# A change to a kernel

A Trainium2 kernel in raw Bass. Each change is traced through the code before it is run; then its result is given, and at the end why.

## The inputs

From the reference program:

~~~python
kernel_name = 'mk_adj_preln_d2_adj_r2_1968fb'
_drawn_inputs = setup_inputs
def setup_inputs(seed: int=0):
    np.random.seed(seed)
    _w = jnp.asarray
    def _rec_inputs():
        import jax
        import jax.numpy as jnp
        _gk = jax.random.key(seed)
        x = -0.0005207 + 1.001 * jax.random.normal(jax.random.fold_in(_gk, 1), (8192, 128), jnp.float32)
        _a = jax.random.bernoulli(jax.random.fold_in(_gk, 2), 0.000976562, (8192, 8192))
        adj = _a.astype(jnp.int32)
        return (x, adj)
    x, adj = _rec_inputs()
    def _L0_gnn_setup():
        import jax, jax.numpy as jnp
        import numpy as np
        N, D = (4096, 128)
        NEG_BIG = -9000000000000000.0
        key = jax.random.key(seed)
        k1, k2, k3 = jax.random.split(key, 3)
        h = jax.random.normal(k1, (N, D), dtype=jnp.float32)
        adj = jax.random.randint(k2, (N, N), 0, 2, dtype=jnp.int32)
        bound = np.sqrt(6.0 / (2 * D + 1)).astype(np.float32)
        a = jax.random.uniform(k3, (2 * D, 1), dtype=jnp.float32, minval=-bound, maxval=bound)
        return {'h': h, 'adj': adj, 'a': a}
    _L0_gnn_all = _L0_gnn_setup()
    _L0_gnn_in = {k: v for k, v in _L0_gnn_all.items() if k in ('a',)}
    del _L0_gnn_all
    def _L1_gnn_setup():
        import jax, jax.numpy as jnp
        import numpy as np
        N = 4096
        IN_F = 128
        OUT_F = 128
        key = jax.random.key(seed)
        k_v, k_adj, k1, k2, k3, kb = jax.random.split(key, 6)
        stdv = 1.0 / np.sqrt(OUT_F)
        V = jax.random.normal(k_v, (N, IN_F), dtype=jnp.float32)
        adj = jax.random.randint(k_adj, (N, N), 0, 4, dtype=jnp.int32)
        w1 = jax.random.uniform(k1, (IN_F, OUT_F), jnp.float32, -stdv, stdv)
        w2 = jax.random.uniform(k2, (IN_F, OUT_F), jnp.float32, -stdv, stdv)
        w3 = jax.random.uniform(k3, (IN_F, OUT_F), jnp.float32, -stdv, stdv)
        bias = jax.random.uniform(kb, (OUT_F,), jnp.float32, -stdv, stdv)
        return {'V': V, 'adj': adj, 'w1': w1, 'w2': w2, 'w3': w3, 'bias': bias}
    _L1_gnn_all = _L1_gnn_setup()
    _L1_gnn_in = {k: v for k, v in _L1_gnn_all.items() if k in ('w1', 'w2', 'w3', 'bias')}
    del _L1_gnn_all
    return {'x': x, 'adj': adj, 'L0_gnn_a': _L0_gnn_in['a'], 'L1_gnn_w1': _L1_gnn_in['w1'], 'L1_gnn_w2': _L1_gnn_in['w2'], 'L1_gnn_w3': _L1_gnn_in['w3'], 'L1_gnn_bias': _L1_gnn_in['bias']}
def setup_inputs(seed=0):
    import zlib
    import numpy as np
    out = dict(_drawn_inputs(seed))
    spreads = {}
    factors = {}
    for name, (base, spread) in spreads.items():
        noise = np.random.default_rng([zlib.crc32(name.encode()), seed]).standard_normal(out[name].shape)
        drawn = base * np.exp(spread * noise) if base else spread * noise
        out[name] = jnp.asarray(drawn.astype(out[name].dtype))
    for name, factor in factors.items():
        out[name] = (out[name] * factor).astype(out[name].dtype)
    return out
~~~

## The kernel

This version passes the check below. Parts that the changes do not touch are left out, as marked.

~~~python
import itertools
from contextlib import ExitStack
import concourse.bass as bass
from concourse import mybir
P = 128
N = 8192
D = 128
NT = N // P
WB = 1024
NB = N // WB
TB = WB // P
GT = 4
NG = NT // GT
GW = GT * WB
NPAIR = NT // 2
MP = NB * NG // 2
D1 = D + 1
CH = 4
NCH = NT // CH
LC = 8
H = NB // 2
KC = LC // CH
NLC = NT // LC
BY_DVE = (3, 6, 9, 14, 15)
BY_PE = [k for k in range(NCH) if k not in BY_DVE]
NPE = len(BY_PE)
PARTS = [slice(0, 2), slice(2, 4), slice(4, LC)] + [slice(g * LC, (g + 1) * LC) for g in range(1, NLC)]
PE_RUNS = [(0, 2), (4, 5), (7, 8), (10, 12), (13, 13)]
NEASED = 14
DVE_ORDER = [("stats", 0), ("stats", 1), ("stats", 2), ("stats", 3), ("dot", 3), ("stats", 4), ("stats", 5), ("dot", 6),
             ("stats", 6), ("dot", 9), ("stats", 7)]
EPS = 1e-5
SLOPE = 0.01
SPREAD = 8.0
SCALE = 4096.0
LIFT = 16.0
MARK = 2.0 ** -9
MARK_BYTE = 1.0
OTHER_BITS = -0x01010102
TOP_BITS = -(1 << 13)
UNIT = 2 * WB
UB = NT // 2
NU = NB * UB
KEPT = 36
FLIGHT = 12
AGAIN_AT = 4
PART_AT = 28
MASKS = 3
PART = 3
LOW = -3.0e38
F32 = mybir.dt.float32
F16 = mybir.dt.float16
BF16 = mybir.dt.bfloat16
F8 = mybir.dt.float8e4
U8 = mybir.dt.uint8
I32 = mybir.dt.int32
ALU = mybir.AluOpType
ACT = mybir.ActivationFunctionType
AX = mybir.AxisListType.X
def unit_order(i):
    old = TB // 2 * i
    if i == 1:
        at = [19, 23, 27, 31]
    else:
        at = [UB - 1 - (old - 1 - k) * UB // old for k in range(old)]
    early, late = iter(range(old)), iter(range(old, UB))
    return [next(early) if pos in at else next(late) for pos in range(UB)]
UNITS = [(i, pos, p) for i in range(NB) for pos, p in enumerate(unit_order(i))]
AT = {(i, p): n for n, (i, pos, p) in enumerate(UNITS)}
def direct(n):
    i, pos, p = UNITS[n]
    return p < TB // 2 * i
DIRECT_TO = list(itertools.accumulate(int(direct(n)) for n in range(NU)))
STORED_TO = [sum(1 for m in range(n % FLIGHT, n + 1, FLIGHT) if not direct(m)) for n in range(NU)]
class Phase:
    def __init__(self, nc, name):
        self.nc, self.name, self.ctx = nc, name, ExitStack()
    def __enter__(self):
        self.ctx.__enter__()
        return self
    def __exit__(self, *a):
        return self.ctx.__exit__(*a)
    def sb(self, name, shape, dt=F32):
        return self.ctx.enter_context(self.nc.sbuf_tensor(f"{self.name}_{name}", shape, dt))
    def ps(self, name, shape, dt=F32):
        return self.ctx.enter_context(self.nc.psum_tensor(f"{self.name}_{name}", shape, dt))
    def sem(self, name):
        return self.ctx.enter_context(self.nc.semaphore(f"{self.name}_{name}"))
    def pool_dma_sem(self, name):
        return self.nc.alloc_semaphore(f"{self.name}_{name}")
def constants(nc, ph):
    ident = ph.sb("ident", [P, P])
    ones = ph.sb("ones", [P, P])
    cleared, made, filled = ph.sem("cleared"), ph.sem("made"), ph.sem("filled")
    with nc.Block() as block:
        @block.gpsimd
        def _(pool):
            nc.gpsimd.memset(ident[:, :], 0.0).then_inc(cleared, 1)
            pool.wait_ge(cleared, 1)
            nc.gpsimd.affine_select(out=ident[:, :], in_=ident[:, :], compare_op=ALU.not_equal, fill=1.0,
                                    base=0, pattern=[[-1, P]], channel_multiplier=1).then_inc(made, 1)
            pool.wait_ge(made, 1)
        @block.vector
        def _(dve):
            nc.vector.memset(ones[:, :], 1.0).then_inc(filled, 1)
            dve.wait_ge(filled, 1)
    return ident, ones
def normalise(nc, ph, block, src, h, on_pe, act_step, dve_step, dve_first=None, src_out=None, sp_last=None,
              LAG=3):
    stats = ph.sb("stats", [P, NT, nc.vector.BN_STATS_DIM])
    mv = ph.sb("mv", [P, NT, 2])
    var, std, rstd, shift = (ph.sb(n, [P, NT]) for n in ("var", "std", "rstd", "shift"))
    loaded = [ph.sem(f"loaded{c}") for c in range(NLC)]
    counted, averaged, biased, rooted, inverted, shifted, normed = (
        ph.sem(n) for n in ("counted", "averaged", "biased", "rooted", "inverted", "shifted", "normed"))
    tiles = src.rearrange("(t p) d -> p t d", p=P)
    def span(c):
        return slice(c * LC, (c + 1) * LC)
    @block.sync
    def _(sp):
        for c in range(NLC):
            if src_out is not None and c == NLC - 1:
                sp.wait_ge(src_out, NB * 16)
            sp.dma_start(h[:, span(c), 0:D], tiles[:, span(c), :]).then_inc(loaded[c], 16)
        if sp_last is not None:
            sp_last(sp)
# ... lines 127 to 167 left out
    def _(pe):
        on_pe(pe, normed)
def scores_phase(nc, name, ident, ones, x, a2, h, h1c, h2c, mean_h, h1b=None):
    with Phase(nc, name) as ph:
# ... lines 172 to 185 left out
        with nc.Block() as block:
            def on_pe(pe, normed):
                pe.wait_ge(a_wide, 3)
                for k in range(NCH + 1):
# ... lines 190 to 198 left out
                    if k >= 1:
# ... lines 200 to 210 left out
                        if h1b is not None:
                            nc.tensor.matmul(pB[:, c % 2, :], a1w[:, :], hT[:, c % 2, :],
                                             start=True, stop=True).then_inc(spread, 1)
                pe.wait_ge(totalled, NLC)
                for t in range(LC):
# ... lines 216 to 218 left out
            def act_step(act, k):
                if k < NCH:
                    act.wait_ge(turned, k + 1)
                    if k >= 2:
                        act.wait_ge(spread if h1b is not None else projected, k - 1)
                    nc.scalar.activation(hT[:, k % 2, :], pT[:, k % 2, :], ACT.Copy).then_inc(hT_ready, 1)
# ... lines 225 to 260 left out
def general_maxima(nc, ident, ones, adjG, h1c, h2c, mb):
    with Phase(nc, "mx") as ph:
# ... lines 263 to 278 left out
        with nc.Block() as block:
            @block.sync
            def _(sp):
                for b in range(2):
                    sp.sem_inc(adj_used[b], 1)
                with sp.Fori(0, NB) as i:
                    with sp.Fori(0, NG) as g:
                        for j in range(GT):
                            q, b = g * 2 + j // 2, j % 2
                            sp.wait_ge(adj_used[b], i * NPAIR + q + 1)
                            sp.dma_start(adj[:, b, :], adjG[bass.ds(i * NG + g, 1), :, j, :].squeeze(0)
                                         ).then_inc(adj_in[b], 16)
# ... lines 291 to 322 left out
            def _(pe):
# ... lines 324 to 332 left out
                with pe.Fori(0, NPAIR) as q:
                    for b in range(2):
                        pe.wait_ge(diag_ready[b], q + 1)
                        pe.wait_ge(row_out[b], q + 1)
                        nc.tensor.matmul(pD[:, b, 0:P], ones[:, :], diag[:, b, :], start=True,
                                         stop=True).then_inc(diag_used[b], 1)
            @block.scalar
            def _(act):
                with act.Fori(0, NPAIR) as q:
                    for b in range(2):
                        act.wait_ge(diag_used[b], q + 2)
                        nc.scalar.activation(mb[:, bass.ds((q * 2 + b) * P, P)], pD[:, b, 0:P],
                                             ACT.Copy).then_inc(row_out[b], 1)
def general_attention(nc, x, adjG, h, h2c, h1b, mb, mean_h, x1):
    with Phase(nc, "at") as ph:
# ... lines 348 to 368 left out
        FIN = 7
# ... lines 370 to 373 left out
            def _(sp):
                for b in range(2):
                    sp.sem_inc(p_ready[b], 1)
                with sp.Fori(0, NB) as i:
                    with sp.Fori(0, NG) as g:
                        for j in range(GT):
                            q, b = g * 2 + j // 2, j % 2
                            sp.wait_ge(p_ready[b], i * NPAIR + q + 1)
                            sp.dma_start(adj[:, b, :], adjG[bass.ds(i * NG + g, 1), :, j, :].squeeze(0)
                                         ).then_inc(adj_in[b], 16)
# ... lines 384 to 451 left out
                def step(i, q, b, first):
                    pe.wait_ge(p_ready[b], i * NPAIR + q + 2)
                    for t in range(TB):
                        last = nc.tensor.matmul(acc[:, t, 0:D1], pw[:, b, t * P:(t + 1) * P],
                                                h[:, bass.ds(q * 2 + b, 1), :].squeeze(1), start=first, stop=False,
                                                skip_group_check=True)
                    last.then_inc(p_used[b], 1)
# ... lines 459 to 466 left out
def values_phase(nc, ident, x1, ws, h, vw):
    K = len(ws)
    with Phase(nc, "va") as ph:
# ... lines 470 to 476 left out
        with nc.Block() as block:
            def on_pe(pe, normed):
                pe.wait_ge(w_in, 16 * K)
                for k in range(NCH + 1):
# ... lines 481 to 488 left out
                    if k >= 1:
                        c = k - 1
                        pe.wait_ge(hT_ready, c + 1)
                        for t in range(CH):
                            if c >= 1:
                                pe.wait_ge(taken, (c - 1) * CH + t + 1)
                            nc.tensor.matmul(pV[:, t, 0:K * D], hT[:, c % 2, t * P:(t + 1) * P],
                                             wt[:, :, :].rearrange("p k d -> p (k d)"),
                                             start=True, stop=True).then_inc(projected, 1)
            def act_step(act, k):
                if k < NCH:
                    act.wait_ge(turned, k + 1)
                    if k >= 2:
                        act.wait_ge(projected, (k - 1) * CH)
                    nc.scalar.activation(hT[:, k % 2, :], pT[:, k % 2, :], ACT.Copy).then_inc(hT_ready, 1)
            def dve_step(dve, k):
                if k < NCH:
                    for n in range(k * CH, (k + 1) * CH):
                        dve.wait_ge(projected, n + 1)
                        nc.vector.tensor_copy(vw[:, n, :, :].rearrange("p k d -> p (k d)"),
                                              pV[:, n % CH, 0:K * D]).then_inc(taken, 1)
                else:
                    dve.wait_ge(taken, NT)
            @block.gpsimd
            def _(pool):
                for k in range(K):
                    pool.dma_start(wt[:, k, :], ws[k]).then_inc(w_in, 16)
            normalise(nc, ph, block, x1, h, on_pe, act_step, dve_step)
def general_kinds(nc, adjG, vw, x1, bias, out):
    K = 3
    with Phase(nc, "ki") as ph:
# ... lines 520 to 529 left out
        FIN = 2
        x1t = x1.rearrange("(i t p) d -> i p t d", p=P, t=TB)
        ot = out.rearrange("(i t p) d -> i p t d", p=P, t=TB)
        with nc.Block() as block:
            @block.sync
            def _(sp):
                for b in range(2):
                    sp.sem_inc(m_ready[b], 1)
                sp.dma_start(brow[:, :], bias.partition_broadcast(P)).then_inc(b_in, 16)
                with sp.Fori(0, NB) as i:
                    with sp.Fori(0, NG) as g:
                        for j in range(GT):
                            q, b = g * 2 + j // 2, j % 2
                            sp.wait_ge(m_ready[b], (i * NPAIR + q) * K + 1)
                            sp.dma_start(adj[:, b, :], adjG[bass.ds(i * NG + g, 1), :, j, :].squeeze(0)
                                         ).then_inc(adj_in[b], 16)
            @block.scalar
            def _(act):
                act.sem_inc(fin, 1)
                with act.Fori(0, NB) as i:
                    act.wait_ge(fin, i * FIN + 1)
                    act.dma_start(xin[:, :, :], x1t[bass.ds(i, 1), :, :, :].squeeze(0)).then_inc(x_in, 16)
                    act.wait_ge(fin, (i + 1) * FIN + 1)
                    act.dma_start(ot[bass.ds(i, 1), :, :, :].squeeze(0), res[:, :, :]).then_inc(x_out, 16)
                    act.wait_ge(x_out, (i + 1) * 16)
# ... lines 555 to 576 left out
            def _(pe):
                def step(i, q, b, first):
                    pe.wait_ge(m_ready[b], (i * NPAIR + q + 1) * K + 1)
                    for t in range(TB):
                        for k in range(K):
                            last = nc.tensor.matmul(acc[:, t, 0:D], mask[:, b, k, t * P:(t + 1) * P],
                                                    vw[:, bass.ds(q * 2 + b, 1), k, :].squeeze(1),
                                                    start=(first and k == 0), stop=False, skip_group_check=True)
                    last.then_inc(m_used[b], 1)
                with pe.Fori(0, NB) as i:
                    pe.wait_ge(fin, i * FIN + 1)
                    step(i, 0, 0, True)
                    step(i, 0, 1, False)
                    with pe.Fori(1, NPAIR) as q:
# ... lines 591 to 609 left out
LOADS = ([(1, g, list(range(H, g // 2 + 1))) for g in range(NG // 2, NG)] +
         [(0, g, list(range(0, min(g // 2 + 1, H)))) for g in range(NG)])
PAIRS = [(0, 1), (6, 7), (2, 5), (3, 4)]
CHUNKS = [(k, c) for k in range(H) for c in range(2)]
SLOTS = 4
LOADED_TO = [sum(len(LOADS[e][2]) for e in range(f % SLOTS, f + 1, SLOTS)) for f in range(len(LOADS))]
CHECKED_TO = list(itertools.accumulate(len(each) for s, g, each in LOADS))
USED_TO = [sum(1 for e in range(f % SLOTS, f + 1, SLOTS) if LOADS[e][1] < NG - 1) for f in range(len(LOADS))]
LEAD = 5
def pairs_of(factors):
    return factors[:, :].rearrange("p (t k d) -> p t k d", t=NT, k=2)
def fast_layers(nc, ident, x, adjG, a2, a_rows, w1, bias, a8d, rise_row, part_row, x1, out, bad):
    FIN, WEIGH, NCK = 2 * TB, 5, len(CHUNKS)
    NDIRECT = DIRECT_TO[NU - 1]
    with Phase(nc, "fp") as ph:
        spread_ok = ph.sb("spread_ok", [P, 1])
        mean_h = ph.sb("mean_h", [P, D])
        factors = ph.sb("ef", [P, NT * 2 * D1], F16)
        rise = ph.sb("rise", [P, 2, WB])
        a8 = ph.sb("a8", [P, KEPT, UNIT], F8)
        both = ph.sb("both", [P, MASKS, 2, WB, 2], F16)
        values = ph.sb("values", [P, NT * D1])
        h = values[:, :].rearrange("p (t d) -> p t d", d=D1)
        vw = values[:, 0:NT * D].bitcast(F16).rearrange("p (t k d) -> p t k d", k=2, d=D)
        xin, tmp = ph.sb("xin", [P, TB, D]), ph.sb("tmp", [P, TB, D])
        part = ph.sb("part", [D, 2, 512])
# ... lines 636 to 642 left out
        big, power, inverse, scale, unscale = (
            ph.sb(n, [P, 1]) for n in ("big", "power", "inverse", "scale", "unscale"))
        bcol, clean, odd, nok, worst = (ph.sb(n, [P, 1]) for n in ("bcol", "clean", "odd", "nok", "worst"))
        stats0, mv0 = ph.sb("stats0", [P, NT, nc.vector.BN_STATS_DIM]), ph.sb("mv0", [P, NT, 2])
        var0, std0, rstd0, away = (ph.sb(n, [P, NT]) for n in ("var0", "std0", "rstd0", "away"))
        hc = ph.sb("hc", [P, 2, NT])
        h1c, h2c = hc[:, 0, :], hc[:, 1, :]
        raw = ph.sb("raw", [P, 2, NT])
        nh2, srise, off, src, srcs = (ph.sb(n, [P, NT]) for n in ("nh2", "srise", "off", "src", "srcs"))
        grown, lifted, head = (ph.sb(n, [P, 2, NT]) for n in ("grown", "lifted", "head"))
        pair = ph.sb("pair", [P, 2, NT, 2], F16)
        ranks = pair[:, :, :, :].rearrange("p k t s -> p k (t s)").bitcast(F32)
        row = ph.sb("row", [NT, P])
        aw, ones = ph.sb("aw", [D, 2]), ph.sb("ones", [1, P])
        back, backs = ph.sb("back", [P, NT]), ph.sb("backs", [P, NT, 2], F16)
        mean_col = ph.sb("mean_col", [D, 1])
        most, top0, width, warm = (ph.sb(n, [P, 1]) for n in ("most", "top0", "width", "warm"))
        rowmax = ph.sb("rowmax", [1, 1])
        bank = ph.ps("bank", [P, 8, 512])
        def slots(name, n):
            return [ph.sem(f"{name}{b}") for b in range(n)]
        def named(*names):
            return [ph.sem(n) for n in names]
        a8_out = slots("a8_out", FLIGHT)
        adj_in = [ph.pool_dma_sem(f"adj_in{b}") for b in range(FLIGHT)]
        masks_ready, masks_used, direct_done, checked = named(
            "masks_ready", "masks_used", "direct_done", "checked")
        weighed, fin, part_out, unseen = named("weighed", "fin", "part_out", "unseen")
        counted, averaged, biased, rooted, inverted, shifted, normed = named(
            "counted", "averaged", "biased", "rooted", "inverted", "shifted", "normed")
        turned, hT_ready, projected, upper, lower = named("turned", "hT_ready", "projected", "upper", "lower")
        ended, topped, scaled, scaled0 = named("ended", "topped", "scaled", "scaled0")
        go, act_step, dve_step, pe_step, sp_step, pool_step = named(
            "go", "act_step", "dve_step", "pe_step", "sp_step", "pool_step")
        made, loaded = ph.sem("made"), slots("loaded", NLC)
        counted0, averaged0, centred0, biased0, rooted0, inverted0, columned, eased, eased_late = named(
            "counted0", "averaged0", "centred0", "biased0", "rooted0", "inverted0", "columned", "eased", "eased_late")
        multiplied, dotted, turned0, hT_ready0, scored, taken, wide_one, half_ready, mean_out = named(
            "multiplied", "dotted", "turned0", "hT_ready0", "scored", "taken", "wide_one", "half_ready", "mean_out")
        backed, meant = named("backed", "meant")
        ended0, crossed, spread, topped0, bounded, exped, paired, risen, rise_out, rowed, rowed_out, warmed = named(
            "ended0", "crossed", "spread", "topped0", "bounded", "exped", "paired", "risen", "rise_out", "rowed",
            "rowed_out", "warmed")
        weighted, headed, tailed = named("weighted", "headed", "tailed")
        a_in, across_in = ph.pool_dma_sem("a_in"), ph.sem("across_in")
        a8_in, used = slots("a8_in", SLOTS), slots("used", SLOTS)
        summed_up, moved, flipped, summed, stored, judged, reduced = named(
            "summed_up", "moved", "flipped", "summed", "stored", "judged", "reduced")
        x_in, x_out, rise_in, part_kept = named("x_in", "x_out", "rise_in", "part_kept")
        w_in, b_in, rows_in, part_in = (ph.pool_dma_sem(n) for n in ("w_in", "b_in", "rows_in", "part_in"))
        xt = x.rearrange("(i t p) d -> i p t d", p=P, t=TB)
        x1t = x1.rearrange("(i t p) d -> i p t d", p=P, t=TB)
        x1h = x1.rearrange("(s c t p) d -> s p c t d", p=P, t=4, s=2)
        ot = out.rearrange("(s c t p) d -> s p c t d", p=P, t=4, s=2)
        ef = pairs_of(factors)
        tiles = x.rearrange("(t p) d -> p t d", p=P)
        across = rise[:, 1, 0:2 * D].rearrange("p (k d) -> p k d", k=2)
        product = tmp[:, :, :].rearrange("p (k t) d -> p k t d", k=2)
        flat = rise_row.rearrange("t p -> (t p)")
        spare = factors[:, :].bitcast(F32)
        oT = spare[:, 0:NCK * 512].rearrange("p (c w) -> p c w", c=NCK)
        rows = spare[:, NCK * 512:2 * NCK * 512].rearrange("p (c t d) -> p c t d", c=NCK, t=4)
# ... lines 705 to 709 left out
        def in_by(n):
            return 16 * (n // FLIGHT + 1)
        def acc(i, t):
            return bank[:, 3 * (i % 2) + t // PART, t % PART * D1:(t % PART + 1) * D1]
        def side(i, k):
            return bank[:, 3 * (i % 2) + k, :]
        def near(half):
            return bank[:, 6 + half, :]
        def span(c):
            return slice(c * LC, (c + 1) * LC)
        def chunk(c):
            return bank[:, PAIRS[c // 2][c % 2], :]
        with nc.Block() as block:
            @block.sync
# ... lines 724 to 767 left out
            def _(act):
                def partial(i):
                    act.wait_ge(direct_done, DIRECT_TO[(i + 1) * UB - 1])
                    act.wait_ge(scaled, 5)
                    if i == 1:
                        act.wait_ge(b_in, 16)
                    else:
                        act.wait_ge(part_kept, 16 * (i - 1))
                    act.sem_inc(act_step, 1)
                    for half in range(2):
                        nc.scalar.activation(part[:, half, :], near(half), ACT.Identity, bias=bcol[:, 0:1],
                                             scale=unscale[:, 0:1]).then_inc(part_out, 1)
                def root(i):
                    act.wait_ge(biased, i + 1)
                    nc.scalar.activation(std[:, :], var[:, :], ACT.Sqrt).then_inc(rooted, 1)
                def norm(i):
                    act.wait_ge(shifted, i + 1)
                    if i:
                        act.wait_ge(turned, i * 2)
                    act.sem_inc(act_step, 1)
                    for t in range(TB):
                        nc.scalar.activation(tmp[:, t, :], xin[:, t, :], ACT.Relu, bias=shift[:, t:t + 1],
                                             scale=rstd[:, t:t + 1]).then_inc(normed, 1)
                def copy(i):
                    if i:
                        act.wait_ge(projected, i * 2)
                    for k in range(2):
                        act.wait_ge(turned, i * 2 + k + 1)
                        nc.scalar.activation(hT[:, k, :], side(i, k), ACT.Copy).then_inc(hT_ready, 1)
                def heads(i):
                    act.wait_ge(scaled, 5)
                    act.wait_ge(tailed, len(PARTS))
                    for k in range(2):
                        act.wait_ge(projected, i * 2 + k + 1)
                        at = i * TB + k * CH
                        nc.scalar.activation(vw[:, at:at + CH, 0, :], side(i, k).rearrange("p (t d) -> p t d", d=D),
                                             ACT.Copy, scale=scale[:, 0:1]).then_inc(upper, 1)
                def weigh_values(q):
                    act.wait_ge(scaled0, 1)
                    for t in range(PARTS[q].start, PARTS[q].stop):
                        nc.scalar.activation(ef[:, t, 0, :], h[:, t, :], ACT.Copy, scale=srcs[:, t:t + 1]
                                             ).then_inc(headed, 1)
                        nc.scalar.activation(h[:, t, :], h[:, t, :], ACT.Copy, scale=srcs[:, t:t + 1]
                                             ).then_inc(weighted, 1)
                def fetch(i):
                    if i:
                        act.wait_ge(normed, i * TB)
                        act.wait_ge(x_out, i * 16)
                    act.sem_inc(act_step, 1)
                    act.dma_start(xin[:, :, :], xt[i]).then_inc(x_in, 16)
                def rise_for(i):
                    if i > 1:
                        act.wait_ge(masks_ready, 2 * UB * (i - 1) + 1)
                    else:
                        act.wait_ge(rowed_out, 16)
                    act.sem_inc(act_step, 1)
                    act.dma_start(rise[:, i % 2, :], flat[i * WB:(i + 1) * WB].partition_broadcast(P)
                                  ).then_inc(rise_in, 16)
                def keep_rows(i):
                    act.wait_ge(fin, (i + 1) * FIN)
                    act.sem_inc(act_step, 1)
                    act.dma_start(x1t[i], xin[:, :, :]).then_inc(x_out, 16)
                def keep_part(i):
                    act.wait_ge(part_out, 2 * i)
                    act.sem_inc(act_step, 1)
                    act.dma_start(part_row[i], part[:, :, :]).then_inc(part_kept, 16)
                def transfer(k):
                    m = BY_PE.index(k)
                    act.wait_ge(turned0, m + 1)
                    if m >= 2:
                        act.wait_ge(scored, m - 1)
                    nc.scalar.activation(hT[:, m % 2, :], bank[:, m % 2, :], ACT.Copy).then_inc(hT_ready0, 1)
                act.dma_start(rise[:, 1, 0:2 * D], a_rows.partition_broadcast(P)).then_inc(across_in, 16)
                act.wait_ge(warmed, 1)
# ... lines 842 to 950 left out
            def _(dve):
# ... lines 952 to 975 left out
                def check(n):
                    if DIRECT_TO[n] > 1:
                        dve.wait_ge(checked, DIRECT_TO[n] - 1)
                    nc.vector.scalar_tensor_tensor(
                        out=seen[:, 0:UNIT // 4], in0=a8[:, n % KEPT, :].bitcast(I32), scalar=OTHER_BITS,
                        in1=seen[:, 0:UNIT // 4], op0=ALU.bitwise_and, op1=ALU.bitwise_or).then_inc(checked, 1)
                def check_again(f):
                    s, g, each = LOADS[f]
                    dve.wait_ge(a8_in[f % SLOTS], 16 * LOADED_TO[f])
                    done = CHECKED_TO[f] - len(each)
                    for at, i in enumerate(each):
                        if done + at:
                            dve.wait_ge(summed_up, done + at)
                        nc.vector.scalar_tensor_tensor(
                            out=seen[:, :], in0=again[f % SLOTS][:, i % H, :, :].rearrange("p j w -> p (j w)")
                            .bitcast(I32), scalar=OTHER_BITS, in1=seen[:, :], op0=ALU.bitwise_and,
                            op1=ALU.bitwise_or).then_inc(summed_up, 1)
                def finish(i):
                    dve.wait_ge(masks_used, (i + 1) * UB)
                    side3 = 3 * (i % 2)
                    nc.vector.tensor_copy(den[:, 0:2 * PART].rearrange("p (k q) -> p k q", k=2),
                                          bank[:, side3:side3 + 2, 0:PART * D1].rearrange("p k (q d) -> p k q d", d=D1)
                                          [:, :, :, D]).then_inc(weighed, 1)
                    nc.vector.tensor_copy(den[:, 2 * PART:TB],
                                          bank[:, side3 + 2, 0:(TB - 2 * PART) * D1].rearrange("p (q d) -> p q d", d=D1)
                                          [:, :, D]).then_inc(weighed, 1)
                    dve.wait_ge(weighed, i * WEIGH + 2)
# ... lines 1003 to 1016 left out
                def measure(i):
                    for t in range(TB):
                        dve.wait_ge(fin, i * FIN + TB + t + 1)
                        nc.vector.bn_stats(out=stats[:, t, :], in_=xin[:, t, :]).then_inc(counted, 1)
                    for t in range(TB):
                        dve.wait_ge(counted, i * TB + t + 1)
                        nc.vector.bn_aggr(out=mv[:, t, :], in_=stats[:, t, :]).then_inc(averaged, 1)
                    dve.wait_ge(averaged, (i + 1) * TB)
                    nc.vector.tensor_scalar(var[:, :], mv[:, :, 1], EPS, None, ALU.add).then_inc(biased, 1)
                def shifts(i):
                    dve.wait_ge(rooted, i + 1)
                    nc.vector.reciprocal(rstd[:, :], std[:, :]).then_inc(inverted, 1)
                    dve.wait_ge(inverted, i + 1)
                    nc.vector.scalar_tensor_tensor(out=shift[:, :], in0=mv[:, :, 0], scalar=-1.0, in1=rstd[:, :],
                                                   op0=ALU.mult, op1=ALU.mult).then_inc(shifted, 1)
                def tails(i):
                    for k in range(2):
                        dve.wait_ge(upper, i * 2 + k + 1)
                        at = i * TB + k * CH
                        nc.vector.scalar_tensor_tensor(
                            out=vw[:, at:at + CH, 1, :], in0=side(i, k).rearrange("p (t d) -> p t d", d=D),
                            scalar=scale[:, 0:1], in1=vw[:, at:at + CH, 0, :], op0=ALU.mult,
                            op1=ALU.subtract).then_inc(lower, 1)
                def weight_ends():
                    dve.wait_ge(w_in, 16)
                    nc.vector.reduce_max(ends[:, 0:1], wt[:, :], AX).then_inc(ended, 1)
                    nc.vector.tensor_scalar(wneg[:, :], wt[:, :], -1.0, None, ALU.mult).then_inc(ended, 1)
                    dve.wait_ge(ended, 2)
                    nc.vector.reduce_max(ends[:, 1:2], wneg[:, :], AX).then_inc(ended, 1)
                    nc.vector.tensor_scalar(nh2[:, :], h2c, -1.0, None, ALU.mult).then_inc(ended, 1)
                    dve.wait_ge(ended, 4)
                    nc.vector.reduce_max(ends[:, 2:3], nh2[:, :], AX).then_inc(ended, 1)
# ... lines 1049 to 1064 left out
                def judge():
                    dve.wait_ge(summed_up, CHECKED_TO[-1])
                    nc.vector.tensor_scalar(seen[:, :].bitcast(F32), seen[:, :], 0.0, -1.0, ALU.is_equal,
                                            ALU.mult).then_inc(judged, 1)
                    nc.vector.tensor_scalar(clean[:, :], spread_ok[:, :], -1.0, 1.0, ALU.mult,
                                            ALU.add).then_inc(judged, 1)
                    dve.wait_ge(judged, 2)
                    nc.vector.reduce_max(odd[:, :], seen[:, :].bitcast(F32), AX).then_inc(judged, 1)
                    dve.wait_ge(judged, 3)
                    nc.vector.tensor_scalar(nok[:, :], odd[:, :], 1.0, clean[:, 0:1], ALU.add,
                                            ALU.max).then_inc(judged, 1)
                def take(first, last):
                    m, many = BY_PE.index(first), last - first + 1
                    got = bank[:, 2 + (m == NPE - 1), 2 * CH * m:2 * CH * (m + many)].rearrange("p (t k) -> p k t", k=2)
                    nc.vector.tensor_copy(raw[:, :, first * CH:(last + 1) * CH], got).then_inc(taken, 1)
                def dot(k):
                    at, m = k * CH, BY_DVE.index(k)
                    if k < NEASED:
                        dve.wait_ge(eased, at + CH)
                    else:
                        dve.wait_ge(eased_late, at + CH - NEASED * CH)
                    dve.wait_ge(across_in, 16)
                    if m:
                        dve.wait_ge(dotted, m)
                    dve.sem_inc(dve_step, 1)
                    nc.vector.tensor_tensor(product, h[:, at:at + CH, 0:D].unsqueeze(1).to_broadcast([P, 2, CH, D]),
                                            across.unsqueeze(2).to_broadcast([P, 2, CH, D]), ALU.mult
                                            ).then_inc(multiplied, 1)
                    dve.wait_ge(multiplied, m + 1)
                    nc.vector.reduce_sum(raw[:, :, at:at + CH], product, AX).then_inc(dotted, 1)
                def value_tails(q):
                    of = PARTS[q]
                    dve.wait_ge(weighted, of.stop)
                    nc.vector.tensor_tensor(ef[:, of, 1, :], h[:, of, :], ef[:, of, 0, :],
                                            ALU.subtract).then_inc(tailed, 1)
                def stats_of(c):
                    dve.wait_ge(loaded[c], 16)
                    for t in range(c * LC, (c + 1) * LC):
                        nc.vector.bn_stats(out=stats0[:, t, :], in_=h[:, t, 0:D]).then_inc(counted0, 1)
                    for t in range(c * LC, (c + 1) * LC):
                        dve.wait_ge(counted0, t + 1)
                        nc.vector.bn_aggr(out=mv0[:, t, :], in_=stats0[:, t, :]).then_inc(averaged0, 1)
                    dve.wait_ge(averaged0, (c + 1) * LC)
                    nc.vector.tensor_scalar(away[:, span(c)], mv0[:, span(c), 0], -1.0, None,
                                            ALU.mult).then_inc(centred0, 1)
                nc.vector.memset(warm[:, :], 0.0).then_inc(warmed, 1)
                for what, k in DVE_ORDER:
                    if what == "stats":
                        stats_of(k)
                    else:
                        dot(k)
                nc.vector.tensor_scalar(var0[:, :], mv0[:, :, 1], EPS, None, ALU.add).then_inc(biased0, 1)
                for t in range(NEASED * CH, NT):
                    nc.vector.tensor_scalar(h[:, t, 0:D], h[:, t, 0:D], mv0[:, t, 0:1], 0.0, ALU.subtract,
                                            ALU.max).then_inc(eased_late, 1)
                dot(NEASED)
                dve.wait_ge(rooted0, 1)
                nc.vector.reciprocal(rstd0[:, :], std0[:, :]).then_inc(inverted0, 1)
                nc.vector.tensor_copy(h[:, :, D], std0[:, :]).then_inc(columned, 1)
                dot(NCH - 1)
                dve.wait_ge(scored, NPE - 1)
                for first, last in PE_RUNS[:-1]:
                    take(first, last)
                dve.wait_ge(scored, NPE)
                take(*PE_RUNS[-1])
# ... lines 1130 to 1137 left out
                dve.wait_ge(crossed, 1)
                nc.vector.reduce_max(rowmax[:, :], bank[0:1, 6, 0:P], AX).then_inc(ended0, 1)
                dve.wait_ge(spread, 1)
                nc.vector.tensor_copy(top0[:, :], bank[:, 7, 0:1]).then_inc(topped0, 1)
                dve.wait_ge(topped0, 1)
                nc.vector.tensor_scalar(off[:, :], h2c, top0[:, 0:1], -SPREAD, ALU.subtract,
# ... lines 1144 to 1166 left out
                for n in range(NU):
# ... lines 1168 to 1173 left out
                    if i == 0 and pos == 2:
                        dve.wait_ge(rowed, 1)
                        nc.vector.tensor_copy(row[:, :], bank[0:NT, 6, P:2 * P]).then_inc(rowed, 1)
                    if i == 1 and pos == MASKS - 1:
                        dve.wait_ge(masks_used, UB)
                        dve.sem_inc(dve_step, 1)
                        nc.vector.reduce_sum(mean_col[:, :], bank[:, 7, 0:2], AX).then_inc(meant, 1)
                    if i == 1 and pos == 0:
                        dve.wait_ge(unseen, 1)
# ... lines 1183 to 1186 left out
                    if i:
                        if i == 1 and pos == 4:
                            dve.wait_ge(meant, 2)
                            nc.vector.tensor_scalar(mean_h[:, :], bank[:, 7, P:2 * P], 1.0 / (SCALE * N), None,
                                                    ALU.mult).then_inc(mean_out, 1)
                            dve.wait_ge(mean_out, 1)
# ... lines 1193 to 1237 left out
            def _(pe):
                def weigh(n):
# ... lines 1240 to 1248 left out
                    for jj in range(2):
# ... lines 1250 to 1252 left out
                        for t in range(TB):
# ... lines 1254 to 1258 left out
                            nc.tensor.matmul(acc(i, t), hi, ef[:, j, 0, :], start=fresh, stop=False,
                                             skip_group_check=True)
                            nc.tensor.matmul(acc(i, t), hi, ef[:, j, 1, :], start=False, stop=False,
                                             skip_group_check=True)
                            last = nc.tensor.matmul(acc(i, t), lo, ef[:, j, 0, :], start=False, stop=False,
                                                    skip_group_check=True)
                        if i == 0:
                            if n == 0 and jj == 0:
                                pe.wait_ge(backed, 3)
                            for k in range(2):
                                last = nc.tensor.matmul(bank[:, 7, 0:2], ef[:, j, k, 0:D], backs[:, j, :],
                                                        start=(pos == 0 and jj == 0 and k == 0), stop=False,
                                                        skip_group_check=True)
                    last.then_inc(masks_used, 1)
                def add_near(n):
# ... lines 1274 to 1280 left out
                    for jj in range(2):
                        j = 2 * p + jj
                        for k in range(2):
                            for half in range(2):
                                at = jj * WB + half * 512
                                last = nc.tensor.matmul(near(half), vw[:, j, k, :], a8[:, n % KEPT, at:at + 512],
                                                        start=(first and jj == 0 and k == 0), stop=False,
                                                        skip_group_check=True)
                    last.then_inc(direct_done, 1)
                def turn(i):
                    for k in range(2):
                        pe.wait_ge(normed, i * TB + (k + 1) * CH)
                        pe.wait_ge(fin, FIN * (i + 1))
                        for q in range(CH):
                            last = nc.tensor.transpose(side(i, k)[:, q * P:(q + 1) * P], tmp[:, k * CH + q, :],
                                                       ident[:, :])
                        last.then_inc(turned, 1)
                def project(i):
                    for k in range(2):
                        pe.wait_ge(hT_ready, i * 2 + k + 1)
                        for q in range(CH):
                            last = nc.tensor.matmul(side(i, k)[:, q * P:(q + 1) * P], hT[:, k, q * P:(q + 1) * P],
                                                    wt[:, :], start=True, stop=True)
                        last.then_inc(projected, 1)
                def part_of(f, c):
                    s, g, each = LOADS[f]
                    k, half = CHUNKS[c]
                    fresh = 2 * (H * s + k) == g
                    for jj in range(GT):
                        for k2 in range(2):
                            last = nc.tensor.matmul(chunk(c), vw[:, g * GT + jj, k2, :],
                                                    again[f % SLOTS][:, k, jj, half * 512:(half + 1) * 512],
                                                    start=(fresh and jj == 0 and k2 == 0), stop=False,
                                                    skip_group_check=True)
                    return last
                def ready(f):
                    pe.wait_ge(a8_in[f % SLOTS], 16 * LOADED_TO[f])
                    pe.wait_ge(lower, 2 * (LOADS[f][1] // 2 + 1))
                    pe.sem_inc(pe_step, 1)
                def cleared_for(s, c, k):
                    if s == 0:
                        pe.wait_ge(summed, c + 1)
                    elif k == 0:
                        pe.wait_ge(lower, 2 * (NB - 1))
                        pe.wait_ge(fin, FIN * (NB - 1))
                    elif k == 1:
                        pe.wait_ge(part_out, 2 * (NB - 1))
                    else:
                        pe.wait_ge(fin, FIN * NB)
                        pe.wait_ge(lower, 2 * (NB - 1))
                def flip(r, c):
                    pe.wait_ge(go, r * NCK + c + 1)
                    for t in range(4):
                        last = nc.tensor.transpose(chunk(c)[:, t * P:(t + 1) * P], oT[:, c, t * P:(t + 1) * P],
                                                   ident[:, :])
                    last.then_inc(flipped, 1)
                pe.wait_ge(made, 2)
                pe.wait_ge(a_in, 16)
                for k in range(NPE + 1):
                    if k < NPE:
                        pe.wait_ge(eased, (BY_PE[k] + 1) * CH)
                        if k >= 2:
                            pe.wait_ge(hT_ready0, k - 1)
                        pe.sem_inc(pe_step, 1)
                        for t in range(CH):
                            last = nc.tensor.transpose(bank[:, k % 2, t * P:(t + 1) * P],
                                                       h[:, BY_PE[k] * CH + t, 0:D], ident[:, :])
                        last.then_inc(turned0, 1)
                    if k >= 1:
                        c = k - 1
                        pe.wait_ge(hT_ready0, c + 1)
                        for t in range(CH):
                            at = 2 * (CH * c + t)
                            last = nc.tensor.matmul(bank[:, 2 + (c == NPE - 1), at:at + 2], hT[:, c % 2, t * P:(t + 1) * P],
                                                    aw[:, :], start=True, stop=True)
                        last.then_inc(scored, 1)
                pe.wait_ge(ended0, 2)
                nc.tensor.transpose(bank[0:1, 6, 0:P], most[:, :], ident[:, :]).then_inc(crossed, 1)
                pe.wait_ge(ended0, 3)
                pe.wait_ge(wide_one, 1)
                nc.tensor.matmul(bank[:, 7, 0:1], ones[:, :], rowmax[:, :], start=True, stop=True).then_inc(spread, 1)
                pe.wait_ge(paired, 4)
                for k in range(2):
                    for q in range(CH):
                        t = k * CH + q
                        last = nc.tensor.transpose(bank[:, 4 + k, q * P:(q + 1) * P],
                                                   ranks[:, 0, t:t + 1].to_broadcast([P, P]), ident[:, :])
                    last.then_inc(risen, 1)
                nc.tensor.transpose(bank[0:NT, 6, P:2 * P], ranks[:, 0, :], ident[:, :]).then_inc(rowed, 1)
                for n in range(NU):
                    i, pos, p = UNITS[n]
                    if n < 3:
                        pe.wait_ge(tailed, n + 1)
                    elif i == 0 and n % 4 == 0:
                        pe.wait_ge(tailed, 3 + n // 4)
                    if i == 1 and pos == 0:
                        pe.wait_ge(w_in, 16)
                        pe.wait_ge(rowed, 2)
                    if i == 1 and pos == MASKS - 1:
                        pe.wait_ge(meant, 1)
                        nc.tensor.matmul(bank[:, 7, P:2 * P], mean_col[:, 0:1].to_broadcast([D, P]), ident[:, :],
                                         start=True, stop=True).then_inc(meant, 1)
                    if i == 1 and pos == 8:
                        pe.wait_ge(mean_out, 1)
                    if i:
                        if pos == 14:
                            turn(i - 1)
                        if pos == 16:
# ... lines 1389 to 1426 left out
        def _(pool):
            pool.sem_clear(range(min(free), max(free) + 1))
        @block.vector
        def _(dve):
            dve.nop()
        @block.scalar
        def _(act):
            act.nop()
        @block.tensor
        def _(pe):
            pe.nop()
        @block.sync
        def _(sp):
            sp.nop()
def graph_layers(nc, x, adjG, a2, a_rows, w1, w2, w3, bias, out):
    x1 = nc.dram_tensor("x1_scratch", (N, D), F32, kind="Internal").ap()
    a8d = nc.dram_tensor("a8_scratch", (NB * NG, P, GW), U8, kind="Internal").ap()
    rise_row = nc.dram_tensor("rise_scratch", (NT, P), F32, kind="Internal").ap()
    part_row = nc.dram_tensor("part_scratch", (NB, D, 2, 512), F32, kind="Internal").ap()
# ... lines 1446 to 1455 left out
def kernel(x, adj, L0_gnn_a, L1_gnn_w1, L1_gnn_w2, L1_gnn_w3, L1_gnn_bias):
# ... lines 1457 to 1471 left out
    aps = {k: nc.dram_tensor(f"in_{k}", v.shape, mybir.dt.from_np(v.dtype), kind="ExternalInput").ap()
           for k, v in arrays.items()}
    out = nc.dram_tensor("out", (N, D), F32, kind="ExternalOutput").ap()
# ... lines 1475 to 1478 left out
~~~

## The check

Each version is built for the chip and then run in the instruction-level simulator with its race detector on. The run must end, and the outputs must be finite and agree with the reference within bounds. A version can fail by a data race, a semaphore race, a deadlock, NaN or inf, wrong values, a read of memory that it has not written, or a refusal by the build. The simulator fills memory that was never written with NaN and refuses most reads of bytes that still belong to an earlier tile.

## Change 1, to the kernel above

~~~diff
--- before.py
+++ after.py
@@ -47,6 +47,7 @@
 PART_AT = 28
 MASKS = 3
 PART = 3
+BUSY = (4, 1, 6, 2)
 LOW = -3.0e38
 F32 = mybir.dt.float32
 F16 = mybir.dt.float16
@@ -658,6 +659,7 @@
         mean_col = ph.sb("mean_col", [D, 1])
         most, top0, width, warm = (ph.sb(n, [P, 1]) for n in ("most", "top0", "width", "warm"))
         rowmax = ph.sb("rowmax", [1, 1])
+        dense = ph.sb("dense", [P, 512], F16)
         bank = ph.ps("bank", [P, 8, 512])
         def slots(name, n):
             return [ph.sem(f"{name}{b}") for b in range(n)]
@@ -683,6 +685,7 @@
         ended0, crossed, spread, topped0, bounded, exped, paired, risen, rise_out, rowed, rowed_out, warmed = named(
             "ended0", "crossed", "spread", "topped0", "bounded", "exped", "paired", "risen", "rise_out", "rowed",
             "rowed_out", "warmed")
+        dense_ready = ph.sem("dense_ready")
         weighted, headed, tailed = named("weighted", "headed", "tailed")
         a_in, across_in = ph.pool_dma_sem("a_in"), ph.sem("across_in")
         a8_in, used = slots("a8_in", SLOTS), slots("used", SLOTS)
@@ -1108,6 +1111,7 @@
                     nc.vector.tensor_scalar(away[:, span(c)], mv0[:, span(c), 0], -1.0, None,
                                             ALU.mult).then_inc(centred0, 1)
                 nc.vector.memset(warm[:, :], 0.0).then_inc(warmed, 1)
+                nc.vector.memset(dense[:, :], 1.0).then_inc(dense_ready, 1)
                 for what, k in DVE_ORDER:
                     if what == "stats":
                         stats_of(k)
@@ -1334,6 +1338,10 @@
                         last = nc.tensor.transpose(chunk(c)[:, t * P:(t + 1) * P], oT[:, c, t * P:(t + 1) * P],
                                                    ident[:, :])
                     last.then_inc(flipped, 1)
+                def busy(times, at):
+                    for _ in range(times):
+                        nc.tensor.matmul(bank[:, at, :], dense[:, 0:P], dense[:, :], start=True, stop=True)
+                pe.wait_ge(dense_ready, 1)
                 pe.wait_ge(made, 2)
                 pe.wait_ge(a_in, 16)
                 for k in range(NPE + 1):
@@ -1354,11 +1362,14 @@
                             last = nc.tensor.matmul(bank[:, 2 + (c == NPE - 1), at:at + 2], hT[:, c % 2, t * P:(t + 1) * P],
                                                     aw[:, :], start=True, stop=True)
                         last.then_inc(scored, 1)
+                busy(BUSY[0], 0)
                 pe.wait_ge(ended0, 2)
                 nc.tensor.transpose(bank[0:1, 6, 0:P], most[:, :], ident[:, :]).then_inc(crossed, 1)
+                busy(BUSY[1], 0)
                 pe.wait_ge(ended0, 3)
                 pe.wait_ge(wide_one, 1)
                 nc.tensor.matmul(bank[:, 7, 0:1], ones[:, :], rowmax[:, :], start=True, stop=True).then_inc(spread, 1)
+                busy(BUSY[2], 0)
                 pe.wait_ge(paired, 4)
                 for k in range(2):
                     for q in range(CH):
@@ -1367,6 +1378,7 @@
                                                    ranks[:, 0, t:t + 1].to_broadcast([P, P]), ident[:, :])
                     last.then_inc(risen, 1)
                 nc.tensor.transpose(bank[0:NT, 6, P:2 * P], ranks[:, 0, :], ident[:, :]).then_inc(rowed, 1)
+                busy(BUSY[3], 0)
                 for n in range(NU):
                     i, pos, p = UNITS[n]
                     if n < 3:
~~~

### Trace

1. The hunks, in order.
 - `BUSY = (4, 1, 6, 2)` is a module constant.
 - `dense` is SBUF `[P, 512]` fp16, 1024 bytes per partition.
 - `dense_ready` is one more `ph.sem`.
 - DVE gets `memset(dense, 1.0)` with an increment of 1, after the `warm` memset.
 - PE gets a helper `busy(times, at)` that writes all of `bank[:, at, :]`, and a wait on `dense_ready`.
 - Four calls, all with `at = 0`, come after the score loop, after `crossed`, after `spread` and after `rowed`.

2. Operands. `dense[:, 0:P]` is a 128x128 fp16 stationary operand and `dense[:, :]` is 128x512 fp16 moving. The output is `[128, 512]` fp32, 2048 bytes, which is exactly one bank. `bank` is `[P, 8, 512]`, so index 0 is in range. Each product is 128.0, which is finite. The fp16 memset goes to SBUF, so the 4-byte PSUM write rule does not touch it.

3. Are the bytes of `dense` written before PE reads them? The memset carries `then_inc(dense_ready, 1)` on the engine instruction itself. PE does `pe.wait_ge(dense_ready, 1)` before the score loop, so before every `busy`. One printed increment meets one wait of 1. The DVE memset waits on nothing from PE, so no cycle arises. `dense` is not written again in the printed lines.

4. Does the first `busy(4, 0)` overwrite a transpose that ACT still reads? `BY_PE` has 16 - 5 = 11 entries, so NPE = 11. Transposes go to `bank[:, k % 2]`: k = 0 to bank 0, k = 5 to bank 1, k = 10 to bank 0. The last one matters. ACT's `transfer` reads `bank[:, m % 2, :]` and increments `hT_ready0` at completion. In trip k = 11, c = 10, PE runs `pe.wait_ge(hT_ready0, 11)`, which needs all eleven ACT copies. Bank 0 has been read in full before the busy matmuls issue.

5. Scores sit in bank 2 (c = 0 to 9) and bank 3 (c = 10). DVE's `take` reads `bank[:, 2 + (m == NPE - 1), ...]`. It may overlap the busy matmuls, but in other banks, and per the Trainium skill's PSUM page different banks do not collide.

6. The second and third calls. DVE reads `bank[0:1, 6, 0:P]` after `crossed`, and bank 7 after `spread`. The busy writes stay in bank 0. The later transposes go to banks 4 and 5 and to bank 6 columns 128 to 255. No printed reader of bank 0 lies in this stretch. PE puts nothing else into bank 0 here, so the unprinted DVE and ACT lines have no fresh result there to fetch.

7. Could `busy(2, 0)` spoil the accumulation of block 0? `acc(0, 0..2)` occupies bank 0, columns 0 to 386. Busy leaves 128.0 with all written-bits set. The first `weigh` uses `start=fresh`; the line that defines `fresh` is left out. Before the change, the transposes for k = 10 had filled columns 0 to 511 of the same bank with data and, being fp32, set bits. A start matmul was therefore already needed there, and it clears the bits of the whole bank. The bit state met by `weigh(0)` is the same as before.

8. Next reader of bank 0 on another engine: `finish(0)` waits `masks_used >= 32`. Those increments ride on later PE matmuls, and the TensorE page states that matmuls complete in program order, so all 13 busy matmuls have ended. Writes by PE to bank 0 are ordered among themselves the same way.

9. Semaphores. The printed `fast_layers` names number about 160 with the slot families, plus one. The freed range in `clear_semaphores` is unseen; `dense_ready` comes from `ph.sem` like its neighbours. It ends at 1 and nothing else waits on it.

10. Space. Known large buffers: a8 73728, both 24576, factors 33024, values 33024, rise 8192, xin and tmp 8192, part 4096, giving 184832 bytes. The printed small ones add about 9500. Lines 636 to 642 hide others (`hT`, `seen`, `wt`), so no total can be formed. The growth is 1024 bytes against roughly 212992 usable.

11. Weighing. No printed line gives a race, a stale read or a changed value. The riskiest new access is the first busy write to bank 0 against ACT's last transfer, closed by `pe.wait_ge(hT_ready0, c + 1)` at c = 10. What remains is a build refusal for space hidden in unprinted allocations. The forecast is a pass.

Verdict before the run: it passes the check (chance of passing: 88 in 100).

### Result

The version passed the check. It also gave the right result on a Trainium2 chip.

## Why change 1 passed

A near version failed with a data race:

~~~text
PsumBankConflict: PSUM bank conflict (core 0): Activation READ(fp_bank) and the earlier PE WRITE(fp_bank) both use PSUM bank 5, partitions 0-31, and nothing orders them: the earlier instruction is PE instruction #112 and engine Activation is only synchronized with PE instructions through #109.
Prior Instruction I-5919 :  PE Matmult out=[dt.float32@fp_bank_set+2560:[[4096, 128], [1, 512]]] in=[dt.float16@fp_dense_set:[[512, 128], [1, 512]], dt.float16@fp_dense_set:[[512, 128], [1, 128]]] start_tensor_calc=True stop_tensor_calc=True tile_size=(128, 128) tile_position=(0, 0) 
[cut]
~~~

From that version to this one:

~~~diff
--- before.py
+++ after.py
@@ -1363,12 +1363,12 @@
                                                     aw[:, :], start=True, stop=True)
                         last.then_inc(scored, 1)
-                busy(BUSY[0], 5)
+                busy(BUSY[0], 0)
                 pe.wait_ge(ended0, 2)
                 nc.tensor.transpose(bank[0:1, 6, 0:P], most[:, :], ident[:, :]).then_inc(crossed, 1)
-                busy(BUSY[1], 5)
+                busy(BUSY[1], 0)
                 pe.wait_ge(ended0, 3)
                 pe.wait_ge(wide_one, 1)
                 nc.tensor.matmul(bank[:, 7, 0:1], ones[:, :], rowmax[:, :], start=True, stop=True).then_inc(spread, 1)
-                busy(BUSY[2], 5)
+                busy(BUSY[2], 0)
                 pe.wait_ge(paired, 4)
                 for k in range(2):
@@ -1379,5 +1379,5 @@
                     last.then_inc(risen, 1)
                 nc.tensor.transpose(bank[0:NT, 6, P:2 * P], ranks[:, 0, :], ident[:, :]).then_inc(rowed, 1)
-                busy(BUSY[3], 5)
+                busy(BUSY[3], 0)
                 for n in range(NU):
                     i, pos, p = UNITS[n]
~~~

It passes because all 13 added matmuls write bank 0, which no other engine is still using. The place where it could most easily have broken is the first call, against ACT's last transfer out of bank 0. `pe.wait_ge(hT_ready0, c + 1)` at c = 10 requires all eleven copies before any `busy` matmul.

The near version wrote bank 5 instead. Just before its fourth call, `nc.tensor.transpose(bank[:, 4 + k, q * P:(q + 1) * P], ...)` fills banks 4 and 5, and `last.then_inc(risen, 1)` releases their reader. Counting PE array instructions from 1 gives 88 up to the last score, 101 after the third call, 109 for the last `risen` transpose, 110 for `rowed`, and 111 and 112 for the fourth call. That fits the message: ACT is synchronized through #109, and #112 is a `dense` matmul into bank 5. The ACT reading lines are left out, so their exact form is likely only. `BUSY[3]` on bank 0 removes that meeting.

The deciding rule is that two engines may not touch one PSUM bank and quadrant unordered. It comes from the message and the Trainium skill's PSUM page.

The trace in hindsight. The forecast was right. Step 4 decided it, with step 6 placing the later transposes in banks 4 and 5, away from the busy writes. Step 9 is false: "number about 160 with the slot families"; the printed `fast_layers` names give 123, and `dense_ready` makes 124. Step 7 rests on the unseen `fresh` line in `weigh`. Steps 6 and 8 call bank 0 free of other readers although parts of the ACT and DVE code are left out. Step 10 could form no total. The pass settles the space doubt and, on the run made, the bank 0 doubts. The chip result was right too.

To carry over. When dummy matmuls are added between real PE work, list for each insertion point which banks hold results that another engine has yet to read, and find the PE wait that proves the chosen bank has been drained.
